# A change to a kernel

A Trainium2 kernel in raw Bass. Each change is traced through the code before it is run; then its result is given, and at the end why.

## The inputs

From the reference program:

~~~python
kernel_name = 'mk_adj_preln_d1_adj_128_a03a24'
_drawn_inputs = setup_inputs
def setup_inputs(seed: int = 0):
    np.random.seed(seed)
    _w = jnp.asarray
    def _rec_inputs():
        import jax
        import jax.numpy as jnp
        _gk = jax.random.key(seed)
        x = -0.000929 + 1 * jax.random.normal(jax.random.fold_in(_gk, 1), (8192, 128), jnp.float32)
        _a = jax.random.bernoulli(jax.random.fold_in(_gk, 2), 0.000976562, (8192, 8192))
        _a = jnp.logical_or(_a, jnp.eye(8192, dtype=bool))
        _af = _a.astype(jnp.float32)
        _af = _af * jax.random.uniform(jax.random.fold_in(_gk, 3), (8192, 8192), jnp.float32, 0.05, 1e+09)
        adj = _af
        return x, adj
    x, adj = _rec_inputs()
    def _L0_gnn_setup():
        import jax, jax.numpy as jnp
        import numpy as np
        N, F_IN, F_OUT, H = (8192, 128, 128, 4)
        NEG = -1000000000.0
        key = jax.random.key(seed)
        k1, k2, k3, k4, k5 = jax.random.split(key, 5)
        x = jax.random.normal(k1, (N, F_IN), dtype=jnp.float32)
        edge = jax.random.uniform(k2, (N, N)) < 0.05
        mask = jnp.where(edge, 0.0, NEG).astype(jnp.float32)
        def xavier(k, shape, fan_in, fan_out):
            lim = float(np.sqrt(6.0 / (fan_in + fan_out)))
            return jax.random.uniform(k, shape, minval=-lim, maxval=lim, dtype=jnp.float32)
        W = xavier(k3, (H, F_IN, F_OUT), F_IN, F_OUT)
        a_src = xavier(k4, (H, F_OUT), F_OUT, 1)
        a_tgt = xavier(k5, (H, F_OUT), F_OUT, 1)
        return {'x': x, 'mask': mask, 'W': W, 'a_src': a_src, 'a_tgt': a_tgt}
    _L0_gnn_all = _L0_gnn_setup()
    _L0_gnn_in = {k: v for k, v in _L0_gnn_all.items() if k in ('W', 'a_src', 'a_tgt', )}
    del _L0_gnn_all
    return {
        "x": x,
        "adj": adj,
        "L0_gnn_W": _L0_gnn_in["W"],
        "L0_gnn_a_src": _L0_gnn_in["a_src"],
        "L0_gnn_a_tgt": _L0_gnn_in["a_tgt"],
    }
def setup_inputs(seed=0):
    import zlib
    import numpy as np
    out = dict(_drawn_inputs(seed))
    spreads = {}
    factors = {}
    for name, (base, spread) in spreads.items():
        noise = np.random.default_rng([zlib.crc32(name.encode()), seed]).standard_normal(out[name].shape)
        drawn = base * np.exp(spread * noise) if base else spread * noise
        out[name] = jnp.asarray(drawn.astype(out[name].dtype))
    for name, factor in factors.items():
        out[name] = (out[name] * factor).astype(out[name].dtype)
    return out
~~~

## The kernel

This version passes the check below. Parts that the changes do not touch are left out, as marked.

~~~python
import math
from contextlib import ExitStack
import concourse.bass as bass
from concourse import mybir
P = 128
F32 = mybir.dt.float32
BF16 = mybir.dt.bfloat16
I32 = mybir.dt.int32
U32 = mybir.dt.uint32
ALU = mybir.AluOpType
ACT = mybir.ActivationFunctionType
AX = mybir.AxisListType
EPS = 1e-5
SLOPE = 0.2
KAPPA = 2.0 ** -5
GAP = 16.5 / KAPPA
UNDERFLOW = 105.0
ROUNDING = 2.0 ** -22
PART = 0.25
E_BIAS = -1.0 - 2.0 * math.log(2.0)
class Arena:
    def __init__(self, tensor, start=0):
        self.tensor, self.at = tensor, start
# ... lines 24 to 37 left out
def gat_kernel(nc, x, adj, W, a_src, a_tgt, out):
    N, F = x.shape
    H, _, O = W.shape
    NT = N // P
    CH = 8
    NC = NT // CH
    assert F == P and O == P and H * O == 512 and NT % (2 * CH) == 0
    with ExitStack() as ctx:
        def sb(name, shape, dt=F32):
            return ctx.enter_context(nc.sbuf_tensor(name, shape, dt))
        c = dict(N=N, F=F, H=H, O=O, NT=NT, CH=CH, NC=NC)
        c["w_sb"] = sb("w_sb", [P, H, O])
        c["wst"] = sb("wst", [P, 2 * H])
        c["ident"] = sb("ident", [P, P])
        c["ones"] = sb("ones", [P, P])
        c["mean"] = sb("mean", [P, NT])
# ... lines 54 to 61 left out
        c["psum"] = [ctx.enter_context(nc.psum_tensor(f"ps{b}", [P, 1024], F32)) for b in range(4)]
        peaked_path(nc, ctx, c, W, a_src, a_tgt, dense_path(nc, ctx, c))
def peaked_path(nc, ctx, c, W, a_src, a_tgt, dense):
    N, F, H, O, NT = (c[k] for k in ("N", "F", "H", "O", "NT"))
    w_sb, wst, ident, ones, mean, rstd, nmr, flag = (
        c[k] for k in ("w_sb", "wst", "ident", "ones", "mean", "rstd", "nmr", "flag"))
    x_t, out_t, adj_r = (c[k] for k in ("x_t", "out_t", "adj_r"))
    NP = 4
    PT = NT // NP
    G = 8
    RT = NT // G
    RC = RT * P
    NQ = 3
    WIDE = NQ * P
    BODY = 3
    NARROW = 4
    WIDTHS = [NQ] * 20 + [1] * NARROW
    STRIPS = len(WIDTHS)
    LOOP_END = BODY * 6
    RING = 12
    AHEAD = RING - G
    LEAD = 3
    FRONT = [(0, 0), (1, 0), (2, 0), (0, 1), (1, 1), (0, 2), (2, 1), (1, 2), (2, 2)]
# ... lines 85 to 87 left out
    LAST_SLOT = 8
    XT = NT // (RING - LAST_SLOT)
    QUAD = 4
    PAIRS = NT // 2
    EARLY = 2
    EARLY_TILES = EARLY * QUAD
    SUMS = [(k * QUAD, (k + 1) * QUAD) for k in range(4)] + [(k * RT, (k + 1) * RT) for k in range(2, G)]
    def sem(name):
        return ctx.enter_context(nc.semaphore(name))
    sums = nc.dram_tensor("sums", [N + P, F], F32).ap()
    sums_t = sums.rearrange("(t p) f -> p t f", p=P)
    checked = nc.dram_tensor("checked", [P], F32).ap()
    sums_rows = sums.rearrange("(p t) f -> p (t f)", p=P)
    ZERO = (N + P) // P * F // 13
    A = Arena(c["arena"])
# ... lines 103 to 128 left out
    flag_f = A.take([1])
    half = A.take([NT])
    var = A.take([NT])
    e_bias = A.take([1])
    part = A.take([1])
    B = Arena(c["arena"], S0 + (RING - 1) * RT * WIDE)
# ... lines 135 to 138 left out
    D = Arena(c["arena"], S0)
    agg = D.take([NT, F])
    osb = D.take([NT, O])
    w_part = D.take([H, O])
    stage = D.take([2, QUAD * P])
    m = D.take([4, 2, H, O])
    s1 = D.take([4, 2, O])
    assert D.at <= S0 + LAST_SLOT * RT * WIDE
    e, s2, x_rows = [], [], []
    for b in range(RING - LAST_SLOT):
        X = Arena(c["arena"], S0 + (LAST_SLOT + b) * RT * WIDE)
        if b < 2:
            e.append(X.take([2, H, O]))
        else:
            s2 += [X.take([2, 2, O]), X.take([2, 2, O])]
        x_rows.append(X.take([XT, O]))
        assert X.at <= S0 + (LAST_SLOT + b + 1) * RT * WIDE
    row_at = ring[:, 2, 2 * RT * P:2 * RT * P + EARLY_TILES * P]
    hot = ring[:, 3, 2 * RT * P:2 * RT * P + EARLY_TILES * P]
    assert EARLY_TILES * P <= RT * P
    turned_ps = [c["psum"][b][:, :].rearrange("p (t i) -> p t i", i=P) for b in (0, 1, 3)]
# ... lines 160 to 162 left out
    v_ps = [c["psum"][b][:, :].rearrange("p (t h o) -> p t h o", t=2, h=H) for b in range(3)]
    agg_ps = [c["psum"][3][:, b * QUAD * P:(b + 1) * QUAD * P] for b in range(2)]
    norm_ps = c["psum"][2][:, 1024 - 2 * H:1024]
    m_last = v_ps[(PAIRS - 3) % 3][:, :, 0:2, :]
    s2_last = agg_ps[1][:, 0:2 * O].rearrange("p (t o) -> p t o", t=2)
    open_in = ident[:, :].bitcast(BF16)
    a_ps = c["psum"][2][:, :].rearrange("p (k h o) -> p k h o", k=2, h=H)
    s_w = sem("weights_landed")
# ... lines 171 to 174 left out
    s_ident = sem("ident_set")
# ... lines 176 to 207 left out
    w_pool = sem("waited_gpsimd")
    t_agg = [sem(f"sums{k}_landed") for k in range(len(SUMS))]
    t_at = sem("row_numbers_set")
    t_hot = sem("last_targets_marked")
    t_turn = sem("tail_sums_turned")
    t_stage = sem("tail_sums_staged")
    t_x = [sem(f"tail_x{k}_landed") for k in range(RING - LAST_SLOT)]
    t_part = sem("tail_quarters_ready")
# ... lines 216 to 233 left out
    def number(g, i):
        return g * BODY + i
    def block_of(t):
        return [k for k, (t0, t1) in enumerate(SUMS) if t0 <= t < t1][0]
    def former_of(g, i):
        return (g, i - 1) if i else (g - 1, BODY - 1)
    def latter_of(g, i):
        return (g, i + 1) if i + 1 < BODY else (g + 1, 0)
    def known(g):
        return isinstance(g, int)
    def first_strip(g, i):
        return known(g) and number(g, i) == 0
    def last_strip(g, i):
        return known(g) and number(g, i) == STRIPS - 1
    def narrow(g, i):
        return max(number(g, i) - (STRIPS - NARROW), 0) if known(g) else 0
    def subs(g, i):
        return WIDTHS[number(g, i)] if known(g) else NQ
    def split(g, i):
        return subs(g, i) == NQ and (not known(g) or number(g, i) >= 2)
    def sets_to(g, i):
        return sum(WIDTHS[:number(g, i)]) if known(g) else number(g, i) * NQ - (NQ - WIDTHS[0])
    def strips_of(engine, body):
        for i in range(BODY):
            body(0, i)
        with engine.Fori(1, LOOP_END // BODY) as g:
            for i in range(BODY):
                body(g, i)
        for Q in range(LOOP_END, STRIPS):
            body(Q // BODY, Q % BODY)
    def slot(i, r):
        return (i * G + r) % RING
    def landed(g, i, r):
        return g * (16 * BODY * G // RING) + 16 * ((i * G + r) // RING + 1)
    def wait_landed(engine, g, i, r):
        if narrow(g, i):
            engine.wait_ge(f_end[narrow(g, i) - 1][r], 16)
        else:
            engine.wait_ge(f_in[slot(i, r)], landed(g, i, r))
    def piece(g, i, r):
        nq = subs(g, i)
        if narrow(g, i):
            k = narrow(g, i)
            n, k = (slot((STRIPS - NARROW) % BODY, r), k) if k < NQ else (r // 2, r % 2)
            return ring[:, n, k * RT * P:(k + 1) * RT * P].rearrange("p (t j) -> p t j", t=RT)
        return ring[:, slot(i, r), 0:RT * nq * P].rearrange("p (t j) -> p t j", t=RT)
    def acc_of(g, i):
        nq, start = subs(g, i), narrow(g, i) % NQ * RT * P
        return acc[:, start:start + RT * nq * P].rearrange("p (t j) -> p t j", t=RT)
    def order(nq):
        if nq == 1:
            return [(r, 0) for r in range(G)]
        return FRONT + [(r, q) for r in range(LEAD, G) for q in range(nq)]
    def buffer_of(g, i, n):
        return ((sets_to(g, i) if known(g) else WIDTHS[0] - NQ) * G + n) % BUFFERS
    def at(g, i, n):
        return sets_to(g, i) * G + n
    def turned_before(g, i, r):
        old = r - AHEAD if r >= AHEAD else r - AHEAD + G
        prior = former_of(g, i) if r >= AHEAD else former_of(*former_of(g, i))
        last = max(n for n, (rr, _) in enumerate(order(subs(*prior))) if rr == old)
        return at(*prior, last + 1)
    def flag_of(engine):
        return engine.value_load(flag[0:1, 0:1], min_val=0, max_val=1)
    def h_of(w):
        return h[:, 2 * w:2 * w + 2, 0:F].unsqueeze(2).to_broadcast([P, 2, H, O])
    def added_before(engine, g, i):
        if not known(g) or number(g, i) > 1:
            engine.wait_ge(f_added, sets_to(*former_of(g, i)) * 16)
    def index_at(g, i):
        if known(g) and number(g, i) in SOON:
            return SOON[number(g, i)]
        nq = subs(g, i)
        return IDX_AT[nq], SUM_AT[nq], COPY_AT[nq]
    IDX_AT = {1: 2, 3: 8}
    SUM_AT = {1: 3, 3: 13}
    COPY_AT = {1: 2, 3: 15}
    SPREAD_AT = 10
    NORM_AT = 1
    LAST_NORM_AT = 4
    SOON = {STRIPS - NARROW - 1: (8, 10, 11)}
    NEXT_AT = {STRIPS - NARROW - 1: 20, STRIPS - NARROW: 6, STRIPS - NARROW + 1: 6, STRIPS - NARROW + 2: 6}
    CHECKS = 18
    CHECKED = 9
    FLAG_AT = 26
    BUFFERS = 3
    OPENED = {0: 1, 1: 2, 2: 3}
    with nc.Block() as block:
        @block.sync
        def _(sp):
            def load_x():
                for i in range(NP):
                    sp.dma_start(h[:, i * PT:(i + 1) * PT, 0:F], x_t[:, i * PT:(i + 1) * PT, :]).then_inc(s_x[i], 16)
            def clear_sums():
                sp.wait_ge(s_zero, 1)
                sp.dma_start(sums_rows, zero.unsqueeze(1).to_broadcast([P, 13, ZERO])).then_inc(s_cleared, 16)
            def load_narrow(g, i, r):
                cols = bass.ds(sets_to(g, i) * P, P)
                sp.dma_start(piece(g, i, r), adj_r[r, :, :, cols]).then_inc(f_end[narrow(g, i) - 1][r], 16)
            def strip(g, i):
                nq, Q = subs(g, i), number(g, i)
                k = narrow(g, i)
                if k:
                    if k == NQ:
                        sp.wait_ge(f_turn, (NT - NARROW) * G)
                    for r in range(AHEAD if k == 1 else 0, G):
                        load_narrow(g, i, r)
                    return
                for r in range(G):
                    cols = bass.ds(sets_to(g, i) * P, nq * P)
                    if r == AHEAD and known(g) and Q == STRIPS - NARROW:
                        for rr in range(AHEAD):
# ... lines 346 to 350 left out
                    elif slot(i, r) == RING - 1:
                        sp.wait_ge(s_set, 3)
                        sp.wait_ge(s_stat, 1)
                    sp.dma_start(piece(g, i, r), adj_r[r, :, :, cols]).then_inc(f_in[slot(i, r)], 16)
                if known(g) and Q == 0:
                    load_x()
# ... lines 357 to 359 left out
            for k, (t0, t1) in enumerate(SUMS):
                if k == EARLY:
                    sp.wait_ge(f_added, NT * 16)
                sp.dma_start(agg[:, t0:t1, :], sums_t[:, t0:t1, :]).then_inc(t_agg[k], 16)
                if t1 % XT == 0:
                    j = t1 // XT - 1
                    sp.dma_start(x_rows[j], x_t[:, j * XT:(j + 1) * XT, :]).then_inc(t_x[j], 16)
            stores = [(k * QUAD, (k + 1) * QUAD) for k in range(NT // QUAD - 1)] + [(NT - 4, NT - 2), (NT - 2, NT)]
            for k, (t0, t1) in enumerate(stores):
                if k == CHECKED:
# ... lines 370 to 383 left out
        def _(pool):
            pool.memset(zero, 0.0).then_inc(s_zero, 1)
            pool.memset(ones[:, :], 1.0).then_inc(s_ones, 1)
            pool.wait_ge(s_ones, 1)
            pool.affine_select(ident[:, :], ones[:, :], pattern=[[-1, P]], compare_op=ALU.is_equal,
                               fill=0.0, base=0, channel_multiplier=1).then_inc(s_ident, 1)
            pool.iota(place, [[1, RT], [RT, P]], 0, 0, allow_small_or_imprecise_dtypes=True)
            pool.iota(range_at, [[RC, G]], 0, 0, allow_small_or_imprecise_dtypes=True)
            pool.iota(first, [[0, 1]], -P // 2, 1, allow_small_or_imprecise_dtypes=True)
            pool.iota(dummy, [[0, 1]], N, 1, allow_small_or_imprecise_dtypes=True).then_inc(s_const, 1)
            pool.sem_inc(f_kept, BODY)
            pool.memset(part, PART)
            pool.memset(e_bias, E_BIAS).then_inc(s_const, 1)
            def former(g, i):
# ... lines 398 to 403 left out
                for q in range(nq):
                    if not (first_strip(g, i) and q == 0):
                        pool.wait_ge(f_added, (sets_to(g, i) + q) * 16)
                    if last_strip(g, i):
                        for k in range(EARLY):
                            pool.wait_ge(t_agg[k], 16)
                    pool.sem_inc(w_pool, 1)
                    pool.indirect_dma_start(sums, bass.IndirectOffsetOnAxis(target[:, i, q:q + 1], 0), rows[:, i, q, 0:F],
                                            None, compute_op=ALU.add).then_inc(f_added, 16)
            def strip(g, i):
                if known(g) and number(g, i) == STRIPS - NARROW:
                    pool.wait_ge(f_turn, sets_to(g, i) * G)
                    pool.iota(row_at, [[1, EARLY_TILES * P]], 0, 0, allow_small_or_imprecise_dtypes=True).then_inc(t_at, 1)
                if not first_strip(g, i):
                    former(*former_of(g, i))
# ... lines 419 to 431 left out
        def _(pe):
            def turn_maxima(g, i, q):
                nq, s = subs(g, i), sets_to(g, i) + q
                pe.wait_ge(f_max, s + 1)
                if not (first_strip(g, i) and q == 0):
                    pe.wait_ge(f_up, s)
                if q == 0 and known(g) and number(g, i) == 1:
                    pe.wait_ge(s_set, 2)
                if q == 0 and (not known(g) or number(g, i) >= 2):
                    pe.wait_ge(f_rows, number(g, i) - 1)
                if q == 0 and known(g) and number(g, i) == 2:
                    pe.wait_ge(g_m, 1)
                for u in range(RT):
                    mm = pe.transpose(cells_ps[:, u * P:(u + 1) * P], acc_of(g, i)[:, u, q * P:(q + 1) * P], ident[:, :])
                mm.then_inc(f_mt, 1)
            def turn_idx(g, i):
                pe.wait_ge(f_idx, number(g, i) + 1)
                for q in range(subs(g, i)):
                    mm = pe.transpose(idx_ps[:, q, :], idx[:, i, q:q + 1].to_broadcast([P, P]), ident[:, :])
                mm.then_inc(f_idt, 1)
            def sum_same(g, i):
                Q = number(g, i)
                pe.wait_ge(f_same, Q + 1)
                if first_strip(g, i):
                    pe.wait_ge(g_w, 1)
                    pe.matmul(norm_ps, ones[:, :], wsq[:, :], start=True, stop=True).then_inc(g_n, 1)
                else:
                    pe.wait_ge(f_rows, Q)
                pe.wait_ge(f_h, sets_to(g, i) + subs(g, i))
                for q in range(subs(g, i)):
                    mm = pe.matmul(sum_ps[:, q, :], same[:, q, :],
                                   h[:, bass.ds(sets_to(g, i) + q, 1), :].rearrange("p t f -> p (t f)"),
                                   start=True, stop=True)
                mm.then_inc(f_sum, 1)
            def turn_chunk(g, i, n):
                nq = subs(g, i)
                r, q = order(nq)[n]
                pe.wait_ge(f_exp, at(g, i, n) + 1)
                if q == 0:
                    wait_landed(pe, g, i, r)
                for m in range(RT):
                    mm = pe.transpose(turned_ps[buffer_of(g, i, n)][:, m, :], piece(g, i, r)[:, m, q * P:(q + 1) * P], ident[:, :])
                mm.then_inc(f_turn, 1)
            def strip(g, i):
                nq, Q = subs(g, i), number(g, i)
                if not known(g) or Q not in [S + 1 for S in NEXT_AT]:
                    turn_maxima(g, i, 0)
                for n in range(nq * G):
                    if nq == NQ and n % LEAD == LEAD - 1 and n // LEAD + 1 < nq:
                        turn_maxima(g, i, n // LEAD + 1)
                    turn_chunk(g, i, n)
                    if first_strip(g, i) and n == SPREAD_AT:
                        spread_rows()
                    if not first_strip(g, i):
                        if n == index_at(g, i)[0]:
                            pe.wait_ge(f_up, sets_to(g, i) + (nq if nq == NQ else 1))
                            turn_idx(*former_of(g, i))
                        if n == index_at(g, i)[1]:
                            sum_same(*former_of(g, i))
                    if known(g) and Q in NEXT_AT and n == NEXT_AT[Q]:
                        turn_maxima(*latter_of(g, i), 0)
            def last_sums(k):
                pe.wait_ge(t_hot, k + 1)
                pe.wait_ge(f_h, NT)
                pe.matmul(agg_ps[k % 2], h[:, NT - 1, 0:F], hot[:, k * QUAD * P:(k + 1) * QUAD * P], start=True, stop=True)
            def add_sums(k):
                pe.wait_ge(t_agg[k], 16)
                for u in range(QUAD):
                    mm = pe.matmul(agg_ps[k % 2][:, u * P:(u + 1) * P], agg[:, k * QUAD + u, :], ident[:, :], start=False,
                                   stop=True, skip_group_check=True)
                mm.then_inc(t_turn, 1)
            def turn_sums(k):
                pe.wait_ge(t_agg[block_of(k * QUAD)], 16)
                pe.wait_ge(t_stage, k - 1)
                for u in range(QUAD):
                    mm = pe.transpose(agg_ps[k % 2][:, u * P:(u + 1) * P], agg[:, k * QUAD + u, :], ident[:, :])
                mm.then_inc(t_turn, 1)
            def project(w):
                k = w * 2 // QUAD
                pe.wait_ge(t_stage, k + 1)
                pe.wait_ge(t_fa, w + 1)
                for i in range(2):
                    at = (w * 2 + i) % QUAD * P
                    mm = pe.matmul(v_ps[w % 3][:, i], stage[:, k % 2, at:at + P], w_part, start=False, stop=True,
                                   skip_group_check=True)
                    if w == PAIRS - 1 and i == 0:
                        mm.then_inc(t_p, 1)
                mm.then_inc(t_p, 1)
            def open_banks(b):
                for i in range(2):
                    mm = pe.matmul(v_ps[b][:, i], open_in[:, 0:P], open_in[:, 0:1].to_broadcast([P, H * O]),
                                   start=True, stop=True)
                mm.then_inc(t_open, 1)
            def spread_rows():
                pe.wait_ge(f_up, WIDTHS[0])
                pe.wait_ge(s_a, 32)
                for k in range(2):
                    mm = pe.matmul(a_ps[:, k], ones[0:1, :], a_row[0:1, k], start=True, stop=True)
                mm.then_inc(s_spread, 1)
            pe.wait_ge(s_ones, 1)
            pe.wait_ge(s_ident, 1)
            strips_of(pe, strip)
            pe.wait_ge(f_exp, NT * G + BUFFERS - 1)
            open_banks(0)
            pe.wait_ge(f_exp, NT * G + BUFFERS)
            open_banks(1)
            turn_idx((STRIPS - 1) // BODY, (STRIPS - 1) % BODY)
            sum_same((STRIPS - 1) // BODY, (STRIPS - 1) % BODY)
            last_sums(0)
            add_sums(0)
            pe.wait_ge(f_rows, STRIPS)
            open_banks(2)
            last_sums(1)
            pe.wait_ge(t_part, 1)
            project(0)
            add_sums(1)
            project(1)
            turn_sums(2)
            for k in range(1, NT // QUAD):
                for w in range(k * QUAD // 2, (k + 1) * QUAD // 2):
                    project(w)
                if k + 2 < NT // QUAD:
                    turn_sums(k + 2)
            pe.wait_ge(g_d, CHECKS)
            go = flag_of(pe)
            with pe.If(go > 0):
                pe.wait_ge(d_begin, 1)
                dense["tensor"](pe)
        @block.scalar
        def _(act):
            def strip(g, i):
                nq, Q = subs(g, i), number(g, i)
                seen = set()
                for n, (r, q) in enumerate(order(nq)):
                    if q not in seen:
                        seen.add(q)
                        act.wait_ge(f_nb, sets_to(g, i) + q + 1)
                    act.wait_ge(f_turn, at(g, i, n) + 1)
                    turned = turned_ps[buffer_of(g, i, n)]
                    act.activation(turned, turned, ACT.Exp, scale=KAPPA, bias=cert[:, i, q, G:G + 1],
                                   accum_out=cert[:, i, q, r:r + 1]).then_inc(f_exp, 1)
                    if not first_strip(g, i) and n == NORM_AT:
                        layer_norm(*former_of(g, i))
                    if last_strip(g, i) and n == LAST_NORM_AT:
                        layer_norm(g, i)
                    if not first_strip(g, i) and n == index_at(g, i)[2]:
                        copy_sum(*former_of(g, i))
                if first_strip(g, i):
                    act.wait_ge(s_stat, 3)
                    act.activation(half[:, :], var[:, :], ACT.Sqrt).then_inc(s_sqrt, 1)
                    act.wait_ge(s_stat, 5)
            def layer_norm(g, i):
                for q in range(subs(g, i)):
                    t = sets_to(g, i) + q
                    tile = h[:, bass.ds(t, 1), 0:F].rearrange("p t f -> p (t f)")
                    act.activation(tile, tile, ACT.Relu, scale=rstd[:, bass.ds(t, 1)],
                                   bias=nmr[:, bass.ds(t, 1)]).then_inc(f_h, 1)
            def copy_sum(g, i):
                nq = subs(g, i)
                act.wait_ge(f_sum, number(g, i) + 1)
                if first_strip(g, i):
                    act.wait_ge(s_cleared, 16)
                added_before(act, g, i)
                act.copy(rows[:, i, 0:nq, :], sum_ps[:, 0:nq, :]).then_inc(f_rows, 1)
            def fill(w):
                act.wait_ge(t_open, OPENED[w % 3])
                if w >= 3:
                    act.wait_ge(t_m, w - 2)
                act.activation(v_ps[w % 3], h_of(w), ACT.Relu, scale=PART, bias=part).then_inc(t_fa, 1)
            act.dma_start(a_row[0:1, 0], a_src.rearrange("(k h) o -> k h o", k=1)).then_inc(s_a, 16)
            act.dma_start(a_row[0:1, 1], a_tgt.rearrange("(k h) o -> k h o", k=1)).then_inc(s_a, 16)
# ... lines 603 to 632 left out
        def _(dve):
            def piece_max(g, i, r):
                nq, Q = subs(g, i), number(g, i)
                if r == 1:
                    cols = slice(P if split(g, i) else 0, nq * P)
                    wait_landed(dve, g, i, 0)
                    wait_landed(dve, g, i, 1)
                    dve.tensor_tensor(acc_of(g, i)[:, :, cols], piece(g, i, 0)[:, :, cols], piece(g, i, 1)[:, :, cols],
                                      ALU.max).then_inc(f_acc, 1)
                else:
                    wait_landed(dve, g, i, r)
                    if r == 2 and split(g, i):
                        dve.wait_ge(f_acc0, Q - 1)
                    dve.wait_ge(f_acc, Q * (G - 2) + r - 1)
                    dve.tensor_tensor(acc_of(g, i), acc_of(g, i), piece(g, i, r), ALU.max).then_inc(f_acc, 1)
            def first_set_max(g, i):
                nq = subs(g, i)
                wait_landed(dve, g, i, 0)
                wait_landed(dve, g, i, 1)
                dve.tensor_tensor(acc_of(g, i)[:, :, 0:P], piece(g, i, 0)[:, :, 0:P], piece(g, i, 1)[:, :, 0:P],
                                  ALU.max).then_inc(f_acc0, 1)
            def last_max(g, i, q):
                nq, Q = subs(g, i), number(g, i)
                cols = slice(q * P, (q + 1) * P)
                if q == 0:
                    wait_landed(dve, g, i, G - 1)
                    dve.wait_ge(f_acc, (Q + 1) * (G - 2))
                dve.tensor_tensor(acc_of(g, i)[:, :, cols], acc_of(g, i)[:, :, cols], piece(g, i, G - 1)[:, :, cols],
                                  ALU.max).then_inc(f_max, 1)
            def column_max(g, i, q):
                Q = number(g, i)
                s = sets_to(g, i) + q
                dve.wait_ge(f_mt, s + 1)
                dve.tensor_reduce(cmx[:, i, q:q + 1], cells_ps[:, :], AX.X, ALU.max).then_inc(f_mx, 1)
                if q == 0:
                    dve.wait_ge(f_kept, Q + 1)
                dve.wait_ge(f_mx, s + 1)
                dve.tensor_scalar(cert[:, i, q, G:G + 1], cmx[:, i, q:q + 1], -KAPPA, None, ALU.mult).then_inc(f_nb, 1)
                dve.scalar_tensor_tensor(cells_ps[:, :], cells_ps[:, :], cmx[:, i, q:q + 1], place,
                                         ALU.is_equal, ALU.mult, accum_out=in_range[:, i, q:q + 1]).then_inc(f_up, 1)
# ... lines 673 to 685 left out
            def find_same(g, i):
                nq, Q = subs(g, i), number(g, i)
                dve.wait_ge(f_idt, Q + 1)
                if not first_strip(g, i):
                    dve.wait_ge(f_sum, Q)
                dve.tensor_tensor(same[:, 0:nq, :], idx_ps[:, 0:nq, :],
                                  idx[:, i, 0:nq].unsqueeze(2).to_broadcast([P, nq, P]), ALU.is_equal).then_inc(f_same, 1)
            def find_target(g, i):
                nq, Q = subs(g, i), number(g, i)
                dve.wait_ge(f_rows, Q + 1)
                if first_strip(g, i):
                    dve.wait_ge(g_n, 1)
                    dve.tensor_reduce(small[:, 2:3], norm_ps, AX.X, ALU.max).then_inc(g_m, 1)
                dve.tensor_scalar(later[:, 0:nq], rows[:, i, 0:nq, F], first, dummy, ALU.is_ge, ALU.mult).then_inc(f_later, 1)
                added_before(dve, g, i)
                dve.wait_ge(f_later, Q + 1)
                dve.tensor_tensor(target[:, i, 0:nq], later[:, 0:nq], idx[:, i, 0:nq], ALU.max).then_inc(f_target, 1)
            def layer_norm():
# ... lines 704 to 710 left out
                dve.tensor_tensor(mean[:, :], me, mo, ALU.add)
                dve.tensor_tensor(half, me, mo, ALU.subtract)
                dve.tensor_tensor(var, qe, qo, ALU.add).then_inc(s_stat, 1)
                dve.wait_ge(s_stat, 1)
                dve.tensor_scalar(mean[:, :], mean[:, :], 0.5, None, ALU.mult)
                dve.tensor_scalar(var, var, 1.0 / F, EPS, ALU.mult, ALU.add)
                dve.scalar_tensor_tensor(half, half, 0.25, half, ALU.mult, ALU.mult).then_inc(s_stat, 1)
                dve.wait_ge(s_stat, 2)
                dve.tensor_tensor(var, var, half, ALU.add).then_inc(s_stat, 1)
                dve.wait_ge(s_const, 1)
                dve.wait_ge(s_weight, 1)
# ... lines 722 to 731 left out
                dve.wait_ge(s_sqrt, 1)
                dve.reciprocal(rstd[:, :], half).then_inc(s_stat, 1)
                dve.wait_ge(s_stat, 4)
                dve.scalar_tensor_tensor(nmr[:, :], mean[:, :], -1.0, rstd[:, :], ALU.mult, ALU.mult).then_inc(s_stat, 1)
                dve.wait_ge(s_first, 1)
            def narrow_strip(g, i):
# ... lines 738 to 756 left out
                    find_rows(*before)
                    piece_max(*after, 6)
                    find_same(*before)
                    last_max(*after, 0)
                    piece_max(*next_but_one, 1)
                    find_target(*before)
                    piece_max(*next_but_one, 2)
                elif k == 2:
                    piece_max(*after, 3)
                    column_max(g, i, 0)
                    find_rows(*before)
                    piece_max(*after, 4)
                    find_same(*before)
                    piece_max(*after, 5)
                    piece_max(*after, 6)
                    last_max(*after, 0)
                    find_target(*before)
                else:
                    column_max(g, i, 0)
                    find_rows(*before)
                    find_same(*before)
                    find_target(*before)
            def strip(g, i):
                nq = subs(g, i)
                if known(g) and number(g, i) >= STRIPS - NARROW:
                    narrow_strip(g, i)
                    return
                after, before = latter_of(g, i), former_of(g, i)
                last_max(g, i, 0)
                for q in range(nq):
                    if q + 1 < nq:
                        last_max(g, i, q + 1)
                    if q == nq - 1 and not first_strip(g, i):
                        find_rows(*before)
                    if q == nq - 1 and split(*after):
                        first_set_max(*after)
                    column_max(g, i, q)
                if first_strip(g, i):
                    layer_norm()
                soon = known(g) and number(g, i) in SOON
                piece_max(*after, 1)
                if not soon:
                    piece_max(*after, 2)
                if not first_strip(g, i):
                    find_same(*before)
                if soon:
                    piece_max(*after, 2)
                piece_max(*after, 3)
                piece_max(*after, 4)
                piece_max(*after, 5)
                if not first_strip(g, i):
                    find_target(*before)
                piece_max(*after, 6)
            def stage_sums(k):
                dve.wait_ge(t_turn, k + 1)
                if k >= 2:
                    dve.wait_ge(t_p, (k - 1) * QUAD // 2)
                dve.tensor_copy(stage[:, k % 2, :], agg_ps[k % 2]).then_inc(t_stage, 1)
            def elu(w):
                dve.wait_ge(t_e, w + 1)
                if w >= 4:
                    dve.wait_ge(t_s2, w - 3)
                dve.scalar_tensor_tensor(m[:, w % 4], e[w % 2], PART, v_ps[w % 3],
                                         ALU.min, ALU.max).then_inc(t_m, 1)
            def last_elu():
                w = PAIRS - 1
                dve.wait_ge(t_s2, w - 3)
                dve.wait_ge(t_s2, w - 3)
                for i in range(2):
                    dve.wait_ge(t_e, w + 1 + i)
                    for half, heads in ((m_last[:, i], slice(0, 2)), (m[:, w % 4, i, 2:4], slice(2, 4))):
                        ins = dve.scalar_tensor_tensor(half, e[w % 2][:, i, heads], PART, v_ps[w % 3][:, i, heads],
                                                       ALU.min, ALU.max)
                    ins.then_inc(t_m, 1)
            def last_heads():
                w = PAIRS - 1
                dve.wait_ge(t_m, w + 2)
                dve.wait_ge(t_s1, w - 3)
                dve.wait_ge(t_stage, NT // QUAD)
                dve.tensor_tensor(s2_last, m_last[:, :, 0, :], m[:, w % 4, :, 2, :], ALU.add)
                dve.tensor_tensor(s2[w % 4][:, :, 1, :], m_last[:, :, 1, :], m[:, w % 4, :, 3, :], ALU.add).then_inc(t_h2, 1)
                dve.wait_ge(t_h2, 1)
                dve.wait_ge(t_o, w - 3)
                dve.tensor_tensor(s1[:, w % 4], s2_last, s2[w % 4][:, :, 1, :], ALU.add).then_inc(t_h1, 1)
            def finish(w):
                tiles = slice(2 * w, 2 * w + 2)
                if w < PAIRS - 1:
                    dve.wait_ge(t_s1, w + 1)
                else:
                    dve.wait_ge(t_h1, 1)
                dve.wait_ge(t_x[2 * w // XT], 16)
                dve.scalar_tensor_tensor(osb[:, tiles, :], s1[:, w % 4], -1.0, x_rows[2 * w // XT][:, 2 * w % XT:2 * w % XT + 2, :],
                                         ALU.add, ALU.add).then_inc(t_o, 1)
            def mark_targets(k):
                cols = slice(k * QUAD * P, (k + 1) * QUAD * P)
                dve.tensor_scalar(hot[:, cols], row_at[:, cols], idx[:, (STRIPS - 1) % BODY, 0:1], None,
                                  ALU.is_equal).then_inc(t_hot, 1)
            lim, neg, nrm = small[:, 0:1], small[:, 1:2], small[:, 2:3]
            def check_rows():
                dve.wait_ge(f_kept, STRIPS + BODY)
                dve.tensor_reduce(tot, hist[:, :, 0:G], AX.X, ALU.add).then_inc(g_d, 1)
                dve.wait_ge(g_d, 1)
                dve.tensor_scalar(tot, tot, 1.0, None, ALU.not_equal).then_inc(g_d, 1)
                dve.tensor_scalar(half, nmr[:, :], 0.0, 0.0, ALU.mult, ALU.not_equal).then_inc(g_d, 1)
                dve.wait_ge(g_d, 3)
                dve.tensor_tensor(tot, tot, half, ALU.max).then_inc(g_d, 1)
                dve.wait_ge(g_d, 4)
                dve.tensor_reduce(bad[:, 1:2], tot, AX.X, ALU.max).then_inc(g_d, 1)
                dve.tensor_reduce(lim, hist[:, :, G], AX.X, ALU.max).then_inc(g_d, 1)
                dve.tensor_reduce(neg, hist[:, :, G], AX.X, ALU.min).then_inc(g_d, 1)
            def check(w):
                if w == 9:
                    dve.wait_ge(g_d, 7)
                    dve.tensor_scalar(neg, neg, -1.0, None, ALU.mult).then_inc(g_d, 1)
                if w == 10:
                    dve.wait_ge(g_d, 8)
                    dve.tensor_tensor(lim, lim, neg, ALU.max).then_inc(g_d, 1)
                if w == 11:
                    dve.wait_ge(g_d, 9)
                    dve.tensor_scalar(lim, lim, -ROUNDING / KAPPA, GAP - UNDERFLOW, ALU.mult, ALU.add).then_inc(g_d, 1)
                if w == 12:
                    dve.wait_ge(g_d, 10)
                    dve.tensor_scalar(lim, lim, 0.0, None, ALU.max).then_inc(g_d, 1)
                if w == 13:
                    dve.wait_ge(g_d, 11)
                    dve.tensor_tensor(lim, lim, lim, ALU.mult).then_inc(g_d, 1)
                if w == 14:
                    dve.wait_ge(g_m, 1)
                    dve.tensor_scalar(nrm, nrm, 4.0 * F * 1.02, None, ALU.mult).then_inc(g_d, 1)
                if w == 15:
                    dve.wait_ge(g_d, 13)
                    dve.tensor_tensor(nrm, nrm, lim, ALU.is_lt).then_inc(g_d, 1)
                if w == 16:
                    dve.wait_ge(g_d, 14)
                    dve.tensor_scalar(bad[:, 2:3], nrm, -1.0, 1.0, ALU.mult, ALU.add).then_inc(g_d, 1)
                if w == 17:
                    dve.wait_ge(g_d, 15)
                    dve.tensor_tensor(bad[:, 0:1], bad[:, 1:2], bad[:, 2:3], ALU.max).then_inc(g_d, 1)
            def set_flag():
                dve.wait_ge(g_r, 16)
                dve.tensor_reduce(flag_f[0:1, 0:1], bad_row, AX.X, ALU.max).then_inc(g_d, 1)
                dve.wait_ge(g_d, CHECKS - 1)
                dve.tensor_copy(flag[:, :], flag_f[0:1, 0:1]).then_inc(g_d, 1)
            dve.wait_ge(s_const, 1)
            for r in range(1, G - 1):
                piece_max(0, 0, r)
            strips_of(dve, strip)
            find_rows((STRIPS - 1) // BODY, (STRIPS - 1) % BODY)
            dve.wait_ge(t_at, 1)
            dve.wait_ge(f_idx, STRIPS)
            mark_targets(0)
            find_same((STRIPS - 1) // BODY, (STRIPS - 1) % BODY)
            mark_targets(1)
            dve.tensor_copy(hist[:, NT - 1:NT, :], cert[:, (STRIPS - 1) % BODY, 0:1, :]).then_inc(f_kept, 1)
            find_target((STRIPS - 1) // BODY, (STRIPS - 1) % BODY)
            stage_sums(0)
            check_rows()
            stage_sums(1)
            for w in range(PAIRS - 1):
                elu(w)
                if w % 2 == 1 and w * 2 // QUAD + 2 < NT // QUAD:
                    stage_sums(w * 2 // QUAD + 2)
                if 4 <= w < PAIRS - 2:
                    finish(w - 4)
                if w >= PAIRS - 3:
                    finish(w - 3)
                check(w)
                if w == FLAG_AT:
                    set_flag()
            last_elu()
            finish(PAIRS - 4)
            last_heads()
            for w in range(PAIRS - 3, PAIRS):
                finish(w)
            go = flag_of(dve)
            with dve.If(go > 0):
                dve.wait_ge(d_begin, 1)
                dense["vector"](dve)
def dense_path(nc, ctx, c):
    N, H, O, NT, CH, NC = (c[k] for k in ("N", "H", "O", "NT", "CH", "NC"))
    w_sb, wst, ident, rstd, nmr, x_t, out_t, adj_t = (
        c[k] for k in ("w_sb", "wst", "ident", "rstd", "nmr", "x_t", "out_t", "adj_t"))
    def sem(name):
        return ctx.enter_context(nc.semaphore(name))
    A = Arena(c["arena"])
    h = A.take([NT, P])
    big = A.take([H * NT * P])
    src_all = big.rearrange("p (h t i) -> p h t i", h=H, t=NT)
    proj = big.rearrange("p (t h o) -> p t h o", t=NT, h=H)
    nat = [A.take([CH * P]) for b in range(2)]
    z = A.take([H, CH, P])
    hc = A.take([P])
    hT = A.take([P])
    w_bc = A.take([H, P])
    src_row = A.take([H, P])
    st = A.take([NT, 2 * H])
    smax = A.take([H])
    nsmax = A.take([NC, H])
    csum = A.take([NC, H])
    nmax = A.take([NT, H])
    rsum = A.take([NT, H])
    xrow = A.take([O])
    fin = A.take([O])
    v = A.take([H, O])
    e = A.take([H, O])
    pT = [c["psum"][b][:, :].rearrange("p (c i) -> p c i", i=P) for b in range(2)]
    pW = c["psum"][2][:, 0:512].rearrange("p (h i) -> p h i", h=H)
    pH = c["psum"][2][:, 512:512 + P]
    pO = c["psum"][3][:, 0:512].rearrange("p (h i) -> p h i", h=H)
    d_h0 = sem("d_x_landed")
    d_h = sem("d_h_ready")
    d_wbc = sem("d_wbc")
    d_hc = sem("d_hc_copied")
    d_hps = sem("d_h_turned")
# ... lines 971 to 991 left out
    COMB = 4
    FINAL = 4
# ... lines 994 to 1014 left out
    def dense_tensor(pe):
        def turn_h(k):
            pe.wait_ge(d_hc, k + 1)
            pe.transpose(pH, hc, ident[:, :]).then_inc(d_hps, 1)
            pe.wait_ge(d_hT, k + 1)
        def spread_src():
            for hd in range(H):
                mm = pe.matmul(pW[:, hd, :], w_bc[:, hd, :], hT, start=True, stop=True, skip_group_check=True)
            return mm
        def turn_adj(n, b, cycle):
            pe.wait_ge(d_nat[b], (cycle + 1) * 16)
            pe.wait_ge(d_z, n + 1)
            for c in range(CH):
                mm = pe.transpose(pT[b][:, c, :], nat[b][:, c * P:(c + 1) * P], ident[:, :])
            mm.then_inc(d_turn, 1)
        pe.sem_inc(d_turn, 2)
        pe.wait_ge(d_wbc, 1)
        with pe.Fori(0, NT) as t:
            turn_h(t)
            spread_src()
            pe.matmul(pH[:, 0:2 * H], hT, wst[:, :], start=True, stop=True).then_inc(d_small, 1)
        with pe.Fori(0, NT) as j:
            with pe.Fori(0, NC // 2) as c:
                for b in range(2):
                    turn_adj(j * NC + c * 2 + b, b, j * (NC // 2) + c)
        with pe.Fori(0, NT) as t:
            turn_h(t + NT)
            pe.matmul(pW[:, :, :], hT, w_sb[:, :, :].rearrange("f h o -> f (h o)"),
                      start=True, stop=True).then_inc(d_small, 1)
        with pe.Fori(0, NT) as t:
            turn_h(t + 2 * NT)
            spread_src().then_inc(d_small, 1)
            pe.wait_ge(d_v, t + 1)
            for gg in range(NC // 2):
                for b in range(2):
# ... lines 1050 to 1053 left out
                    for c in range(CH):
                        for hd in range(H):
                            mm = pe.matmul(pO[:, hd, :], z[:, hd, c, :], proj[:, g * CH + c, hd, :],
                                           start=(g == 0 and c == 0 and hd == 0), stop=(g == NC - 1 and c == CH - 1),
                                           skip_group_check=True)
                    mm.then_inc(d_zfree, 1)
    def dense_scalar(act):
        def copy_h(k, t):
            act.copy(hc, h[:, t, :]).then_inc(d_hc, 1)
            act.wait_ge(d_hps, k + 1)
            act.copy(hT, pH).then_inc(d_hT, 1)
            act.wait_ge(d_small, k + 1)
# ... lines 1066 to 1092 left out
    def dense_vector(dve):
        def scores(n, src, tgt, T):
            dve.wait_ge(d_zfree, n + 1)
            dve.tensor_tensor(z[:, :, :, :], src, tgt, ALU.add).then_inc(d_u, 1)
            dve.wait_ge(d_u, n + 1)
            dve.scalar_tensor_tensor(z[:, :, :, :], z[:, :, :, :], SLOPE, z[:, :, :, :],
                                     ALU.mult, ALU.max).then_inc(d_l, 1)
            dve.wait_ge(d_l, n + 1)
            dve.wait_ge(d_turn, n + 3)
            dve.tensor_tensor(z[:, :, :, :], z[:, :, :, :],
                              T[:, :, :].rearrange("p (g c) i -> p g c i", g=1).to_broadcast([P, H, CH, P]),
                              ALU.add).then_inc(d_z, 1)
            dve.wait_ge(d_z, n + 3)
# ... lines 1106 to 1149 left out
        with dve.Fori(0, NT) as t:
            dve.wait_ge(d_small_out, t + NT + 1)
            for gg in range(NC // 2):
                for b in range(2):
                    n = t * NC + gg * 2 + b + S1
                    tiles = slice((gg * 2 + b) * CH, (gg * 2 + b + 1) * CH)
                    scores(n, src_row[:, :, :].unsqueeze(2).to_broadcast([P, H, CH, P]),
                           st[:, tiles, H:2 * H].rearrange("p c h -> p h c").unsqueeze(3).to_broadcast([P, H, CH, P]),
# ... lines 1158 to 1177 left out
_INS = ["x", "adj", "L0_gnn_W", "L0_gnn_a_src", "L0_gnn_a_tgt"]
def kernel(**inputs):
    import numpy as np
    import concourse.bacc as bacc
    from concourse.bass_utils import run_bass_kernel_spmd
    nc = bacc.Bacc("TRN2", target_bir_lowering=False, num_devices=1)
    arrays, args = {}, []
    for name in _INS:
        a = np.ascontiguousarray(inputs[name])
        arrays[f"in_{name}"] = a
        args.append(nc.dram_tensor(f"in_{name}", a.shape, mybir.dt.from_np(a.dtype), kind="ExternalInput").ap())
    shape = inputs["x"].shape
    args.append(nc.dram_tensor("out", shape, F32, kind="ExternalOutput").ap())
# ... lines 1191 to 1194 left out
~~~

## The check

Each version is built for the chip and then run in the instruction-level simulator with its race detector on. The run must end, and the outputs must be finite and agree with the reference within bounds. A version can fail by a data race, a semaphore race, a deadlock, NaN or inf, wrong values, a read of memory that it has not written, or a refusal by the build. The simulator fills memory that was never written with NaN and refuses most reads of bytes that still belong to an earlier tile.

## Change 1, to the kernel above

~~~diff
--- before.py
+++ after.py
@@ -490,25 +490,26 @@
                             sum_same(*former_of(g, i))
                     if known(g) and Q in NEXT_AT and n == NEXT_AT[Q]:
                         turn_maxima(*latter_of(g, i), 0)
-            def last_sums(k):
-                pe.wait_ge(t_hot, k + 1)
+            def last_sums(k, half):
+                pe.wait_ge(t_hot, 2 * k + half + 1)
                 pe.wait_ge(f_h, NT)
-                pe.matmul(agg_ps[k % 2], h[:, NT - 1, 0:F], hot[:, k * QUAD * P:(k + 1) * QUAD * P], start=True, stop=True)
-            def add_sums(k):
+                pe.matmul(agg_ps[k % 2][:, half * 2 * P:(half + 1) * 2 * P], h[:, NT - 1, 0:F],
+                          hot[:, (2 * k + half) * 2 * P:(2 * k + half + 1) * 2 * P], start=True, stop=True)
+            def add_sums(k, half):
                 pe.wait_ge(t_agg[k], 16)
-                for u in range(QUAD):
+                for u in range(2 * half, 2 * half + 2):
                     mm = pe.matmul(agg_ps[k % 2][:, u * P:(u + 1) * P], agg[:, k * QUAD + u, :], ident[:, :], start=False,
                                    stop=True, skip_group_check=True)
                 mm.then_inc(t_turn, 1)
             def turn_sums(k):
                 pe.wait_ge(t_agg[block_of(k * QUAD)], 16)
-                pe.wait_ge(t_stage, k - 1)
+                pe.wait_ge(t_stage, 2 * k - 2 if k < EARLY + 2 else EARLY + k - 1)
                 for u in range(QUAD):
                     mm = pe.transpose(agg_ps[k % 2][:, u * P:(u + 1) * P], agg[:, k * QUAD + u, :], ident[:, :])
                 mm.then_inc(t_turn, 1)
             def project(w):
                 k = w * 2 // QUAD
-                pe.wait_ge(t_stage, k + 1)
+                pe.wait_ge(t_stage, w + 1 if k < EARLY else EARLY + k + 1)
                 pe.wait_ge(t_fa, w + 1)
                 for i in range(2):
                     at = (w * 2 + i) % QUAD * P
@@ -537,15 +538,19 @@
             open_banks(1)
             turn_idx((STRIPS - 1) // BODY, (STRIPS - 1) % BODY)
             sum_same((STRIPS - 1) // BODY, (STRIPS - 1) % BODY)
-            last_sums(0)
-            add_sums(0)
+            last_sums(0, 0)
+            add_sums(0, 0)
+            last_sums(0, 1)
+            add_sums(0, 1)
             pe.wait_ge(f_rows, STRIPS)
             open_banks(2)
-            last_sums(1)
             pe.wait_ge(t_part, 1)
             project(0)
-            add_sums(1)
+            last_sums(1, 0)
+            last_sums(1, 1)
             project(1)
+            add_sums(1, 0)
+            add_sums(1, 1)
             turn_sums(2)
             for k in range(1, NT // QUAD):
                 for w in range(k * QUAD // 2, (k + 1) * QUAD // 2):
@@ -807,8 +812,12 @@
                 if not first_strip(g, i):
                     find_target(*before)
                 piece_max(*after, 6)
+            def stage_pair(w):
+                cols = slice(w % 2 * 2 * P, (w % 2 + 1) * 2 * P)
+                dve.wait_ge(t_turn, w + 1)
+                dve.tensor_copy(stage[:, w // 2, cols], agg_ps[w // 2][:, cols]).then_inc(t_stage, 1)
             def stage_sums(k):
-                dve.wait_ge(t_turn, k + 1)
+                dve.wait_ge(t_turn, EARLY + k + 1)
                 if k >= 2:
                     dve.wait_ge(t_p, (k - 1) * QUAD // 2)
                 dve.tensor_copy(stage[:, k % 2, :], agg_ps[k % 2]).then_inc(t_stage, 1)
@@ -832,7 +841,7 @@
                 w = PAIRS - 1
                 dve.wait_ge(t_m, w + 2)
                 dve.wait_ge(t_s1, w - 3)
-                dve.wait_ge(t_stage, NT // QUAD)
+                dve.wait_ge(t_stage, EARLY + NT // QUAD)
                 dve.tensor_tensor(s2_last, m_last[:, :, 0, :], m[:, w % 4, :, 2, :], ALU.add)
                 dve.tensor_tensor(s2[w % 4][:, :, 1, :], m_last[:, :, 1, :], m[:, w % 4, :, 3, :], ALU.add).then_inc(t_h2, 1)
                 dve.wait_ge(t_h2, 1)
@@ -847,8 +856,8 @@
                 dve.wait_ge(t_x[2 * w // XT], 16)
                 dve.scalar_tensor_tensor(osb[:, tiles, :], s1[:, w % 4], -1.0, x_rows[2 * w // XT][:, 2 * w % XT:2 * w % XT + 2, :],
                                          ALU.add, ALU.add).then_inc(t_o, 1)
-            def mark_targets(k):
-                cols = slice(k * QUAD * P, (k + 1) * QUAD * P)
+            def mark_targets(w):
+                cols = slice(w * 2 * P, (w + 1) * 2 * P)
                 dve.tensor_scalar(hot[:, cols], row_at[:, cols], idx[:, (STRIPS - 1) % BODY, 0:1], None,
                                   ALU.is_equal).then_inc(t_hot, 1)
             lim, neg, nrm = small[:, 0:1], small[:, 1:2], small[:, 2:3]
@@ -906,12 +915,15 @@
             dve.wait_ge(f_idx, STRIPS)
             mark_targets(0)
             find_same((STRIPS - 1) // BODY, (STRIPS - 1) % BODY)
-            mark_targets(1)
+            for w in range(1, 2 * EARLY):
+                mark_targets(w)
             dve.tensor_copy(hist[:, NT - 1:NT, :], cert[:, (STRIPS - 1) % BODY, 0:1, :]).then_inc(f_kept, 1)
             find_target((STRIPS - 1) // BODY, (STRIPS - 1) % BODY)
-            stage_sums(0)
+            stage_pair(0)
+            stage_pair(1)
             check_rows()
-            stage_sums(1)
+            stage_pair(2)
+            stage_pair(3)
             for w in range(PAIRS - 1):
                 elu(w)
                 if w % 2 == 1 and w * 2 // QUAD + 2 < NT // QUAD:
~~~

### Trace

1. The hunks in order.
 - `last_sums(k, half)`: waits `t_hot` for `2 * k + half + 1`, and one 512-column matmul becomes two of 256 columns into `agg_ps[k % 2]`.
 - `add_sums(k, half)`: two 128-column tiles per call, one `t_turn` increment each.
 - `turn_sums`, `project`: new `t_stage` thresholds.
 - PE tail: halves of k=0 run last/add/last/add; halves of k=1 run last, last, `project(1)`, add, add.
 - DVE: `stage_pair(w)` copies 256 columns into `stage`; `stage_sums` waits `EARLY + k + 1`.
 - `last_heads`: waits `t_stage` for `EARLY + NT // QUAD`.
 - `mark_targets(w)`: 256 columns of `hot` per call; four calls in all.
 - DVE tail: four marks, four `stage_pair` calls around `check_rows`.

2. Shapes. N is 8192, so NT=64, G=8, RT=8, QUAD=4, PAIRS=32, EARLY=2, EARLY_TILES=8. `row_at` and `hot` have 8*128 = 1024 columns. `mark_targets(w)` covers 256w to 256w+255; w=0..3 fills all 1024. `last_sums(k, half)` reads `hot` columns (2k+half)*256 onward: 0, 256, 512, 768. Each is written by the mark with the same number, and `t_hot` >= 1, 2, 3, 4 is exactly that mark on one in-order queue. `row_at` comes from the pool iota and `t_at`, waited for before the first mark. No read of unwritten `hot`.

3. `t_turn` counts. add_sums gives 1 and 2 for k=0, then 3 and 4 for k=1; `turn_sums(2)` gives 5, and `turn_sums(63//4=15)` gives 18. `stage_pair(w)` waits w+1: 1, 2, 3, 4. `stage_sums(2)` waits 2+2+1=5; `stage_sums(15)` waits 18. These agree.

4. `t_stage` counts. Pairs give 1..4, `stage_sums(2)` gives 5, `stage_sums(15)` gives 18. `turn_sums(2)`: 2*2-2=2, so both halves of agg_ps[0] were copied. `turn_sums(3)`: k<4, gives 4, so both halves of agg_ps[1] were copied. `turn_sums(4)`: 2+4-1=5, i.e. stage_sums(2). `turn_sums(15)`: 16, i.e. stage_sums(13). `project(0)` waits 1, `project(1)` 2, `project(2)` 3, `project(3)` 4; `project(4)` has k=2 and waits 5; `project(31)` has k=15 and waits 18. `last_heads` waits 2+16=18. All counts close.

5. Can the staging buffer be overwritten early? `stage_pair(0)` and `(1)` write slot 0 halves, `(2)` and `(3)` slot 1 halves. `project(w)` reads `(w*2+i) % 4 * P`: w=0 columns 0..255, w=1 columns 256..511, matching. `stage_sums(2)` waits `t_p` >= 1*4//2 = 2, so projects 0 and 1 are over. Closed by `dve.wait_ge(t_p, (k - 1) * QUAD // 2)`.

6. Does the new order deadlock? PE: `project(0)` needs `t_stage` 1, from `stage_pair(0)`, which needs `t_turn` 1, already issued. `project(1)` needs `t_stage` 2, from `stage_pair(1)`, which needs `t_turn` 2, issued before `project(0)`. `last_sums(1, ...)` needs `t_hot` up to 4, marked before any staging, and `f_h` at `NT`, already waited for in `last_sums(0, ...)`. DVE then waits at `stage_pair(2)` until add_sums(1,0), which follows `project(1)` and so needs `t_fa` 2. `fill(1)` waits `t_open` >= 2 only and has w<3, so no `t_m`; the ACT tail order is in omitted lines. Nothing printed closes a cycle.

7. PSUM layout. `psum[3]` has 1024 fp32 columns, two banks of 512. `agg_ps[0]` is one full bank and `agg_ps[1]` the other. Both halves of a k therefore share one bank and all quadrants. The PSUM page of the Trainium skill states that a matmul with the first-in-group flag clears written-bits over the whole 2 KiB bank on the quadrants written, without touching data, and that a later matmul without it overwrites where the bit is clear.

8. k=0 by hand. `last_sums(0,0)` start=True: bits cleared in the bank, columns 0..255 written and set. `add_sums(0,0)` start=False: adds to columns 0..255. `last_sums(0,1)` start=True: all bits cleared, columns 256..511 written; columns 0..255 keep finished data. `add_sums(0,1)` adds to 256..511. Values for k=0 are right.

9. k=1 by hand. `last_sums(1, 0)` start=True: columns 0..255 hold h-times-hot for tiles 4 and 5, bits set. `last_sums(1, 1)` start=True in the same bank: bits of columns 0..255 are cleared, columns 256..511 written and set. `project(1)` writes `v_ps[1]`, which is `psum[1]`, so it restores no bits here. `add_sums(1, 0)` with `start=False`: bits of columns 0..255 are clear, so `agg` tiles 4 and 5 overwrite the earlier product. `add_sums(1, 1)`: bits set, so it adds properly. The last set's contribution to rows 512..767 is lost.

10. Is the lost part already in `agg`? The pool waits `t_agg[k]` for k<EARLY in the last strip before its `indirect_dma_start`, so blocks 0 and 1 are loaded without the last set. The PE product is the only path. The last set holds 128 columns; each has about 8 random entries of 8192 plus a diagonal, with uniform weights up to 1e9, so its peak row is nearly uniform over 8192. About 128*256/8192 = 4 columns target rows 512..767. A row losing a full h vector, when its sum typically has about one term, changes by order one through `project`. No later term restores it, and `skip_group_check=True` silences a check on the accumulating matmul. The result is finite.

11. Bank collision between engines? `stage_pair(0)` waits only `t_turn` >= 1 and reads columns 0..255 of the k=0 bank while `last_sums(0,1)` and `add_sums(0,1)` may write columns 256..511 there; likewise `stage_pair(2)` against `add_sums(1,1)`. No semaphore orders either pair. The skill's PSUM page says same bank and quadrant accesses by two engines collide even at disjoint columns. The bytes are disjoint, so a detector that goes by bytes stays silent; one that goes by banks reports it. This is a true second hazard, dependent on timing on the chip.

12. Operands: 256-column fp32 outputs stay in one bank, and all DVE slices are 4-byte unit-step. No build objection appears.

13. Ranking. The lost accumulation in step 9 happens on every schedule, because PE matmuls complete in program order. The bank overlap in step 11 depends on timing and on the detector's granularity, and is the main alternative. The forecast is finite wrong values in a few output rows between 512 and 767, with a reported bank conflict as runner-up.

Verdict before the run: it gives wrong values (chance of passing: 4 in 100).

### Result

The version failed with a data race.

~~~text
PsumBankConflict: PSUM bank conflict (core 0): DVE READ(ps3) and the earlier PE WRITE(ps3) both use PSUM bank 6, partitions 0-31, and nothing orders them: the earlier instruction is PE instruction #4749 and engine DVE is only synchronized with PE instructions through #4746.
Prior Instruction I-3866 :  PE Matmult out=[dt.float32@ps3_set+384:[[1024, 128], [1, 128]]] in=[dt.float32@ident_set:[[128, 128], [1, 128]], dt.float32@arena_set+8640:[[52200, 128], [1, 128]]] start_tensor_calc=False stop_tensor_calc=True tile_size=(128, 128) tile_position=(0, 0)  update:S[tail_sums_turned]++1
Current Instruction I-6743 : DVE TensorCopy wait:S[tail_sums_turned]>=1 out=[dt.float32@arena_set+25152:[[52200, 128], [1, 256]]] in=[dt.float32@ps3_set:[[1024, 128], [1, 256]]]  update:S[tail_sums_staged]++1
~~~

## Trying a fix

Step 11 found it: `stage_pair(0)`'s copy waits only for PE #4746, the end of `add_sums(0, 0)`; #4749 ends `add_sums(0, 1)`, also in bank 6. Step 9's cleared bits share that layout. Each half needs its own bank, reused only after its copy; later waiting would undo the split.

~~~diff
--- before.py
+++ after.py
@@ -494,15 +494,17 @@
                 pe.wait_ge(t_hot, 2 * k + half + 1)
                 pe.wait_ge(f_h, NT)
-                pe.matmul(agg_ps[k % 2][:, half * 2 * P:(half + 1) * 2 * P], h[:, NT - 1, 0:F],
+                if k:
+                    pe.wait_ge(t_stage, half + 1)
+                pe.matmul(agg_ps[half][:, half * 2 * P:(half + 1) * 2 * P], h[:, NT - 1, 0:F],
                           hot[:, (2 * k + half) * 2 * P:(2 * k + half + 1) * 2 * P], start=True, stop=True)
             def add_sums(k, half):
                 pe.wait_ge(t_agg[k], 16)
                 for u in range(2 * half, 2 * half + 2):
-                    mm = pe.matmul(agg_ps[k % 2][:, u * P:(u + 1) * P], agg[:, k * QUAD + u, :], ident[:, :], start=False,
+                    mm = pe.matmul(agg_ps[half][:, u * P:(u + 1) * P], agg[:, k * QUAD + u, :], ident[:, :], start=False,
                                    stop=True, skip_group_check=True)
                 mm.then_inc(t_turn, 1)
             def turn_sums(k):
                 pe.wait_ge(t_agg[block_of(k * QUAD)], 16)
-                pe.wait_ge(t_stage, 2 * k - 2 if k < EARLY + 2 else EARLY + k - 1)
+                pe.wait_ge(t_stage, EARLY + k - 1)
                 for u in range(QUAD):
                     mm = pe.transpose(agg_ps[k % 2][:, u * P:(u + 1) * P], agg[:, k * QUAD + u, :], ident[:, :])
@@ -816,5 +818,5 @@
                 cols = slice(w % 2 * 2 * P, (w % 2 + 1) * 2 * P)
                 dve.wait_ge(t_turn, w + 1)
-                dve.tensor_copy(stage[:, w // 2, cols], agg_ps[w // 2][:, cols]).then_inc(t_stage, 1)
+                dve.tensor_copy(stage[:, w // 2, cols], agg_ps[w % 2][:, cols]).then_inc(t_stage, 1)
             def stage_sums(k):
                 dve.wait_ge(t_turn, EARLY + k + 1)
~~~

Pairs 0 and 2 use bank 6, pairs 1 and 3 bank 7. Pairs 2 and 3 wait for `t_stage` 1 and 2, and `turn_sums(2)` and `turn_sums(3)` for 3 and 4, so every copy precedes reuse. The two starts for `k` = 1 clear different banks, so both sums survive. The main risk is the unprinted ScalarE tail: `stage_pair(2)` still depends on `project(1)` and thus `fill(1)`, which likely runs early enough. Chance of passing: 87 in 100.

The patched version passed the check.

The run confirms that the patched version passes, values included; it was not run on a chip. The patch cures the fault: bank 6 takes the even pairs, bank 7 the odd ones. It gives up two overlaps: `last_sums(1, 1)` now waits for the copy of `stage_pair(1)`, and `turn_sums(2)` for that of `stage_pair(2)`. The forecast's worry about `fill(1)` was a guess at left-out lines, and no deadlock came. No run tested the `turn_sums` hunk alone.

## Why change 1 failed

Two engines may not be in one PSUM bank and quadrant at once, whatever the columns; the Trainium skill's PSUM page states it, and the check applies it. In the earlier kernel `t_turn` rose only after all four tiles of a bank, and PE's next write there came behind a wait on `t_stage`, in `turn_sums`.

A run on the chip could go wrong too (not run): the PSUM page measures error 1004 and wrong reads when such accesses overlap, disjoint columns included.

The trace in hindsight. Step 11 found the unordered pair that stopped the run, but left it open: "a detector that goes by bytes stays silent; one that goes by banks reports it". The check's own list names a data race without its granularity; the PSUM page gives the rule by bank and quadrant. Whether the two accesses overlap on a chip does depend on timing, as step 13 says, but the check asks whether anything orders them, and step 11 had shown that no semaphore does. It also ranked a fault visible only in the compared output above one met at `stage_pair(0)`, before `last_sums(1, 0)` has been reached.

The lost sum in step 9 follows from the code and the written-bits rule: `last_sums(1, 1)` clears the bits of columns 0..255 before `add_sums(1, 0)` adds there. No run shows it, since the failing run stopped earlier. The patched version does not have it. It keeps the order of the calls, but the two `start=True` matmuls for `k` = 1 clear different banks.

The semaphore counts in steps 3 and 4 hold on recount for the failing version.

To carry over. When a PSUM hand-off is split into halves with an earlier semaphore increment, check that PE writes nothing more to that bank and quadrant until the reader has signalled, even at disjoint columns. Rank an unordered pair met during the run above a wrong value found at its end.
